# A change to a kernel

A Trainium2 kernel in raw Bass. Each change is traced through the code before it is run; then its result is given, and at the end why.

## The inputs

From the reference program:

~~~python
kernel_name = 'mk_prb_d1_jaxref_r4_4993da'
_drawn_inputs = setup_inputs
def setup_inputs(seed: int=0):
    np.random.seed(seed)
    _w = jnp.asarray
    def _L0_attn_setup():
        import jax, jax.numpy as jnp
        import numpy as np
        EMBED_DIM = 256
        NUM_HEADS = 16
        HEAD_DIM = EMBED_DIM // NUM_HEADS
        LN_EPS = 1e-05
        def _layernorm(x, g, b):
            mu = jnp.mean(x, axis=-1, keepdims=True)
            var = jnp.mean(jnp.square(x - mu), axis=-1, keepdims=True)
            return (x - mu) * jax.lax.rsqrt(var + LN_EPS) * g + b
        key = jax.random.key(seed)
        ks = jax.random.split(key, 5)
        N, L, C = (32, 577, EMBED_DIM)
        x = jax.random.normal(ks[0], (N, L, C), dtype=jnp.float32)
        ln1_g = jnp.ones((C,), dtype=jnp.float32)
        ln1_b = jnp.zeros((C,), dtype=jnp.float32)
        w_in = jax.random.normal(ks[1], (3 * C, C), dtype=jnp.float32) * C ** (-0.5)
        b_in = jax.random.normal(ks[2], (3 * C,), dtype=jnp.float32) * 0.02
        w_out = jax.random.normal(ks[3], (C, C), dtype=jnp.float32) * C ** (-0.5)
        b_out = jax.random.normal(ks[4], (C,), dtype=jnp.float32) * 0.02
        return {'x': x, 'ln1_g': ln1_g, 'ln1_b': ln1_b, 'w_in': w_in, 'b_in': b_in, 'w_out': w_out, 'b_out': b_out}
    _L0_attn_in = _L0_attn_setup()
    def _L0_ffn_setup():
        import jax, jax.numpy as jnp
        import numpy as np
        EMB = 256
        FF = 4 * EMB
        def _ternary(w):
            scale = jnp.maximum(jnp.mean(jnp.abs(w)), 1e-08)
            w_t = jnp.clip(jnp.round(w / scale), -1.0, 1.0)
            return w + jax.lax.stop_gradient(w_t - w)
        key = jax.random.key(seed)
        kx, k1, k2, kb1, kb2 = jax.random.split(key, 5)
        x = jax.random.normal(kx, (4, 512, EMB), dtype=jnp.float32)
        lim1 = 1.0 / np.sqrt(EMB)
        lim2 = 1.0 / np.sqrt(FF)
        W1 = jax.random.uniform(k1, (FF, EMB), jnp.float32, -lim1, lim1)
        b1 = jax.random.uniform(kb1, (FF,), jnp.float32, -lim1, lim1)
        W2 = jax.random.uniform(k2, (EMB, FF), jnp.float32, -lim2, lim2)
        b2 = jax.random.uniform(kb2, (EMB,), jnp.float32, -lim2, lim2)
        return {'x': x, 'W1': W1, 'b1': b1, 'W2': W2, 'b2': b2}
    _L0_ffn_in = _L0_ffn_setup()
    _d = {'L0_attn_x': _L0_attn_in['x'], 'L0_attn_ln1_g': _L0_attn_in['ln1_g'], 'L0_attn_ln1_b': _L0_attn_in['ln1_b'], 'L0_attn_w_in': _L0_attn_in['w_in'], 'L0_attn_b_in': _L0_attn_in['b_in'], 'L0_attn_w_out': _L0_attn_in['w_out'], 'L0_attn_b_out': _L0_attn_in['b_out'], 'L0_ffn_W1': _L0_ffn_in['W1'], 'L0_ffn_b1': _L0_ffn_in['b1'], 'L0_ffn_W2': _L0_ffn_in['W2'], 'L0_ffn_b2': _L0_ffn_in['b2']}
    _x0 = _d['L0_attn_x']
    _d['L0_attn_x'] = jax.random.normal(jax.random.fold_in(jax.random.key(seed), 1), (2, 2048, 256), dtype=_x0.dtype)
    del _x0
    return _d
def setup_inputs(seed=0):
    import zlib
    import numpy as np
    out = dict(_drawn_inputs(seed))
    spreads = {'L0_attn_ln1_g': (1.0, 0.6), 'L0_attn_ln1_b': (0.0, 0.8)}
    factors = {'L0_attn_w_in': 8.0,
     'L0_attn_b_in': 8.0,
     'L0_attn_w_out': 8.0,
     'L0_attn_b_out': 64.0,
     'L0_ffn_b1': 25.32,
     'L0_ffn_b2': 64.0}
    for name, (base, spread) in spreads.items():
        noise = np.random.default_rng([zlib.crc32(name.encode()), seed]).standard_normal(out[name].shape)
        drawn = base * np.exp(spread * noise) if base else spread * noise
        out[name] = jnp.asarray(drawn.astype(out[name].dtype))
    for name, factor in factors.items():
        out[name] = (out[name] * factor).astype(out[name].dtype)
    return out
~~~

## The kernel

This version passes the check below. Parts that the changes do not touch are left out, as marked.

~~~python
from contextlib import ExitStack
import concourse.bass as bass
from concourse import mybir
F32 = mybir.dt.float32
F16 = mybir.dt.float16
I32 = mybir.dt.int32
ALU = mybir.AluOpType
ACT = mybir.ActivationFunctionType
AX = mybir.AxisListType
ds = bass.ds
P = 128
EPS = 1e-5
BANK = 512
ROT = 3
ROWS = 48
KROWS = 50
TILE = 64
TOP = 2.0 ** 12
SHIFT = 2.0 ** 15
EXPONENT = 0x7F800000
XS = 256.0
HTOP = 2.0 ** 14
AHEAD = 2
STEPS = 4
WARM = 16
PERIOD = "BBAPBBAPBBAPBBAP"
def wait(eng, sem, value):
    if not isinstance(value, int) or value > 0:
        eng.wait_ge(sem, value)
def attention_ffn(nc, x, cols, rows, w_qv, w_o, w_1, w_2, ident, out):
    NB, L, C = x.shape
    FF = w_1.shape[1] // (C // P)
    D = 16
    H = C // D
    NH = NB * H
    KC = C // P
    KF = FF // P
    NBLK = L // P
    NCH = L // BANK
    TG = BANK // P
    NT = NB * L // P
    NG = NT // TG
    HC = P // D
    NPER = NBLK // 2
    NA = NBLK * (NCH // 2)
    NE = NBLK * NCH
    W = 2 * BANK
    HALF = BANK // 2
    SCALE = 1.0 / float(D) ** 0.5
# ... lines 50 to 52 left out
    q_dram = nc.dram_tensor("q_parts", (2, C, NB * L), F16, kind="Internal").ap()
    o_dram = nc.dram_tensor("o_heads", (NH, NCH, 2 * D, BANK), F32, kind="Internal").ap()
    r_dram = nc.dram_tensor("o_recip", (NH, NCH, BANK), F32, kind="Internal").ap()
    ctx = ExitStack()
    with ctx:
        def sb(name, shape, dt=F32):
            return ctx.enter_context(nc.sbuf_tensor(name, shape, dt))
        def sem(name):
            return ctx.enter_context(nc.semaphore(name))
# ... lines 62 to 84 left out
        nhalf = sb("nhalf", [P, 2])
        expo = sb("minus_half", [P, 2, TG])
        gabs = sb("g_abs", [P, KC])
        babs = sb("b_abs", [P, KC])
# ... lines 89 to 96 left out
        unsig = sb("sigma_inverse", [P, 1])
        esc = sb("exp_scale", [P, 1])
        hs = sb("hidden_scale", [P, 1])
        hu = sb("hidden_unscale", [P, 1])
        vsc = sb("v_scale", [P, 1])
        vun = sb("v_unscale", [P, 1])
        gq_col = sb("sigma_g", [P, KC])
        gv_col = sb("v_scale_g", [P, KC])
        bqe_col = sb("bq_with_b", [P, KC])
        sbq_col = sb("sigma_bq", [P, KC])
        bv2 = sb("scaled_bv", [P, 2, C])
        bv_abs = sb("bv_abs", [P, C])
        bq_abs = sb("bq_abs", [P, C])
        ready = sb("table_ready", [P, 1])
        bv_sum = sb("bv_with_b", [P, C])
        vbound_row = sb("v_bound_row", [P, C])
        obound = sb("out_bound", [P, 1])
        ofloor = sb("out_floor", [P, 1])
        oinv = sb("out_floor_inverse", [P, 1])
        osc = sb("wo_scale", [P, 1])
        yun = sb("y_unscale", [P, 1])
        xn = sb("xn", [P, TG, C])
        zn = sb("zn", [P, TG, C])
        stats = sb("stats", [P, TG, 6])
        mv = sb("mean_var", [P, TG, 2])
        carrier = sb("wait_carrier", [P, 1])
        veps = sb("var_eps", [P, 2, TG])
        rstd = sb("rstd", [P, 2, TG])
        x1 = sb("x1", [P, KC, BANK], F16)
        x2 = sb("x2", [P, KC, BANK], F16)
        z1 = sb("z1", [P, KC, BANK], F16)
        z2 = sb("z2", [P, KC, BANK], F16)
        scr = sb("weight_scratch", [P, 4, BANK])
        below_sb = sb("below_half", [P, 4, BANK])
        wl = sb("wo_last", [P, C + 1])
        r_last = sb("recip_last", [P, NBLK])
        qp = sb("q_split", [P, KC, 2, BANK], F16)
        hid = sb("hidden", [P, KF, BANK])
        below = below_sb[:, :, :].rearrange("p i n -> p (i n)")
        scratch = [scr[:, n, :].rearrange("p (k c) -> p k c", k=KC) for n in range(4)]
        absq, absv, wqs, wvs = scratch
        wos, abso = absq, absv
        hp = [w[:, :].bitcast(F16).rearrange("p (f n) -> p f n", f=KF) for w in (w1, w2)]
        resid = sb("resid", [P, NT, C])
        v_all = sb("v_all", [P, NT, C])
        key = [sb(f"key{i}", [P, L], F16) for i in range(ROT)]
        qry = [sb(f"qry{i}", [P, L], F16) for i in range(ROT)]
        vst = sb("v_ones", [P, NBLK, 2 * D])
        prob = [w1, w2]
        part_max = [sb(f"part_max{i}", [P, NBLK, 2]) for i in range(2)]
        neg_max = sb("neg_max", [P, NBLK])
        max_rest = sb("max_rest", [P, NBLK])
        unit = sb("shift_unit", [P, NBLK])
        max_split = sb("max_split", [P, 2, NBLK], F16)
        max_rows = sb("max_rows", [2 * NBLK, P], F16)
        o_sb = sb("o_evacuated", [P, BANK])
        def flat(t):
            return t[:, :, :].rearrange("p a b -> p (a b)")
        def f32(t, n):
            return flat(t).bitcast(F32)[:, n * BANK:(n + 1) * BANK]
        pieces = [(0, H), (H, H + HC), (H + HC, NH - 1)]
        spread = [t[:, :, :, :].rearrange("p a b c -> p (a b c)").bitcast(F32) for t in (wqp, wvp)] + [wq.rearrange("p k c -> p (k c)")]
        shapes = [((h1 - h0) * L // n, n) for (h0, h1), n in zip(pieces, (2 * P, P, P))]
        sums = [t[0:r, 0:n] for t, (r, n) in zip(spread, shapes)]
        rsum = [t[0:r, 2 * P:2 * P + n] for t, (r, n) in zip(spread, shapes)]
        NT0 = KC * NCH
        NTILE = NT0 + NCH
        HR = P - D
        o_tile = [below_sb[:, n, :] for n in range(4)]
        r_tile = [scr[:, n, :] for n in range(4)]
        o_rest = [flat(t)[0:HR, n * BANK:(n + 1) * BANK] for t in (xn, zn) for n in range(2)]
        r_rest = [f32(t, n)[0:HR, :] for t in (w1t, w2t) for n in range(2)]
        on = [hid[:, n, :].bitcast(F16).rearrange("p (s n) -> p s n", s=2) for n in range(NT0)] + [x1, x2, z1, z2]
        on_rest = [scr[0:HR, n, :].bitcast(F16).rearrange("p (s n) -> p s n", s=2) for n in range(NCH)]
        o_last = [qp[:, k, :, :].rearrange("p s n -> p (s n)").bitcast(F32) for k in range(2)]
        def o_parts(g, k):
            if g < NCH:
                return on[KC * g + k]
            return on_rest[g - NCH] if k else on[NT0 + g - NCH]
        ps = ctx.enter_context(nc.psum_tensor("ps", [P, 8 * BANK], F32))
        def bank(b, n=1):
            return ps[:, b * BANK:(b + n) * BANK]
# ... lines 179 to 190 left out
        py = [bank(2), bank(3)]
# ... lines 192 to 221 left out
        s_q = sem("q_psum")
        s_qa = sem("q_part1")
        s_q2 = sem("q_part2")
        s_qs = sem("q_stored")
        s_v = sem("v_psum")
        s_vd = sem("v_done")
        s_h = sem("hidden_psum")
        s_g = sem("gelu_done")
        s_h1 = sem("hidden_part1")
        s_h2 = sem("hidden_part2")
        s_f = sem("ffn_psum")
        s_ra = sem("resid_ffn_added")
        s_lh = sem("first_half_loaded")
        s_ld = [sem(f"head_loaded{i}") for i in range(ROT)]
        s_a = sem("pass_a")
        s_r = sem("row_max")
        s_m = sem("max_dve")
        s_mp = sem("max_split_pool")
        s_mt = sem("max_transposed")
        s_mc = sem("max_copied")
        s_mr = sem("max_rows_in_place")
        s_b = sem("pass_b")
        s_e = sem("exp_done")
        s_vs = sem("v_staged")
        s_pv = sem("pv_done")
        s_o = sem("o_evacuated")
        s_os = sem("o_stored")
        s_wl = sem("wo_last_loaded")
        s_wz = sem("wo_last_zeroed")
        s_oa = sem("wo_abs")
        s_ob = sem("out_bound_psum")
        s_od = sem("out_scale")
        s_ow = sem("wo_scaled")
        s_op = sem("wo_part2")
        s_sl = sem("sums_loaded")
        s_rc = sem("recip_done")
        s_rw = sem("recip_stored")
        s_ol = [sem(f"o_pair_loaded{i}") for i in range(2)]
        s_on = sem("o_normalised")
        s_kl = [sem(f"o_rest_loaded{j}") for j in range(NCH)]
        s_kp = sem("o_rest_parts")
        s_kn = sem("o_rest_normalised")
        s_y = sem("y_psum")
        s_yd = sem("y_added")
        s_yl = sem("y_last_psum")
        s_lr = sem("last_recip")
        s_ld2 = sem("y_last_added")
        s_out = sem("out_stored")
        BETWEEN = (0, 1, 3, 5)
        BETWEEN_LAST = (1, 2, 3, 4, 5, 6)
        ROWS_AT = (2, 1, 1, 0)
        ROWS_AT_LAST = (2, 2, 2, 0)
        EARLY = 6
        HALF_GROUPS = NG // NB // 2
        HALF_STEPS = NBLK // 2
        assert HALF_STEPS + len(BETWEEN) * (NG - 1 - NG // NB) + EARLY + len(BETWEEN_LAST) == NA
        assert HALF_STEPS == len(BETWEEN) * HALF_GROUPS
        def row_step(h, a):
            if h:
                return a // 2, a % 2
            if a < HALF_STEPS:
                return a, 0
            if a < 2 * HALF_STEPS:
                return a - HALF_STEPS, 1
            return a // 2, a % 2
        def tile(c):
            return TILE * (c % 2)
        def a_step(eng, h, v, a):
            pair = pa[a % 2]
            wait(eng, s_r, NA * h + a - 1)
            blk, side = row_step(h, a)
            for j in range(2):
                c = 2 * side + j
                r = tile(c)
                mm = eng.matmul(pair[:, j * BANK:(j + 1) * BANK], key[v][r:r + ROWS, blk * P:(blk + 1) * P],
                                qry[v][r:r + ROWS, c * BANK:(c + 1) * BANK], start=True, stop=True)
            mm.then_inc(s_a, 1)
        MAX_AT = 56
        EVAC_AT = 4
        TURNS = NE + 1
        assert ROT * TURNS % len(pb) == 0
        def ring_bank(k, i, last):
            return pb[(TURNS * k + i + (i >= MAX_AT and not last)) % len(pb)]
        def max_bank(k):
            return pb[(TURNS * ((k + ROT - 1) % ROT) + MAX_AT) % len(pb)][:, 0:P // 2].bitcast(F16)
        def max_transpose(eng, h, k):
            eng.wait_ge(s_mp, 2 * h + 2)
            wait(eng, s_e, NE * (h - 1) + MAX_AT - len(pb) + 1)
            eng.transpose(max_bank(k)[0:2 * NBLK, 0:P], max_split[:, :, :].rearrange("p s k -> p (s k)"), idh[:, :]).then_inc(s_mt, 1)
        def pv_half(eng, h, kb, x):
# ... lines 312 to 314 left out
            if x == 0 or whole:
# ... lines 316 to 318 left out
                if kb == 0:
                    wait(eng, s_o, h)
            c0, c1 = (0, BANK) if whole else (x * HALF, (x + 1) * HALF)
            for c in range(NCH):
                mm = eng.matmul(pv[32 * c:32 * c + 2 * D, c0:c1], vst[:, kb, :],
                                prob[kb % 2][:, c * BANK + c0:c * BANK + c1], start=(kb == 0), stop=(kb == NBLK - 1 and x == 1))
            if x:
                mm.then_inc(s_pv, 1)
        def b_chunk(eng, h, v, kb, c):
# ... lines 328 to 332 left out
            elif MAX_AT <= i < MAX_AT + len(pb) - 1:
                eng.wait_ge(s_e, NE * h + i - len(pb) + 2)
            else:
                wait(eng, s_e, NE * h + i - len(pb) + 1)
            r = tile(c)
            eng.matmul(ring_bank(v, i, False), key[v][r:r + KROWS, kb * P:(kb + 1) * P],
                       qry[v][r:r + KROWS, c * BANK:(c + 1) * BANK], start=True, stop=True).then_inc(s_b, 1)
        def pe_head(eng, j, k):
# ... lines 341 to 344 left out
            for q in range(NPER):
                steps = iter([(1 if q + AHEAD < NPER else 2, STEPS * ((q + AHEAD) % NPER) + n) for n in range(STEPS)])
                for what in PERIOD:
                    if what == "B":
# ... lines 349 to 352 left out
                    elif what == "P":
# ... lines 354 to 357 left out
                        kb, x = kb + x, 1 - x
                    else:
                        ahead, a = next(steps)
                        if left >= ahead:
# ... lines 362 to 364 left out
        def last_at(n):
            return [m for m in range(NBLK) if min(m // TG * TG + TG + 1 + m % TG, NBLK) == n]
        def last_chunk(eng, i):
            h, v = NH - 1, (NH - 1) % ROT
            kb, c = i % NBLK, i // NBLK
            if i == 0:
                eng.wait_ge(s_mr, 32 * (h + 1))
            eng.wait_ge(s_e, NE * h + i - len(pb) + 1)
            r = tile(i)
            eng.matmul(ring_bank(v, i, True), key[v][r:r + KROWS, kb * P:(kb + 1) * P],
                       qry[v][r:r + KROWS, c * BANK:(c + 1) * BANK], start=True, stop=True).then_inc(s_b, 1)
        def pv_block(eng, n):
            h, c, k0 = NH - 1, n // TG, n % TG * NCH
            eng.wait_ge(s_e, NE * h + NCH * (n + 1))
            if n == 0 or n == 2:
                eng.wait_ge(s_vs, 2 * h + 1 + n // 2)
            if k0 == 0:
                eng.wait_ge(s_o, h + max(0, c - 1))
            for j in range(NCH):
                mm = eng.matmul(pv_last[c % 2][32 * j:32 * j + 2 * D, :], vst[:, k0 + j, :],
                                prob[n % 2][:, j * BANK:(j + 1) * BANK], start=(k0 == 0), stop=(k0 == NBLK - NCH))
            mm.then_inc(s_pv, 1)
        def project(eng, n, j):
            g, t = n // 2, 2 * (n % 2) + j
            if j == 0:
                if n == 0:
                    eng.wait_ge(s_op, 1)
                if g < NCH:
                    eng.wait_ge(s_on, 3 * KC * (g + 1))
                else:
                    eng.wait_ge(s_on, 3 * (NT0 + g - NCH + 1))
                    eng.wait_ge(s_kn, g - NCH + 1)
                wait(eng, s_yd, n - 1)
            terms = [(k, a, b) for k in range(KC) for a, b in ((0, 0), (1, 0), (0, 1))]
            for m, (k, a, b) in enumerate(terms):
                rows = HR if g >= NCH and k else P
                mm = eng.matmul(py[n % 2][:, j * C:(j + 1) * C], o_parts(g, k)[0:rows, a, t * P:(t + 1) * P],
                                wop[0:rows, b, k, :], start=(m == 0), stop=(m == len(terms) - 1))
            if j:
                mm.then_inc(s_y, 1)
        def project_last(eng, m):
            c, t = m // TG, m % TG
            eng.wait_ge(s_o, NH + c)
            if m < 3 * TG:
                wait(eng, s_ld2, m)
            eng.matmul(pl[m][:, 0:C + 1], o_last[c % 2][:, t * P:(t + 1) * P], wl[:, :], start=True, stop=True).then_inc(s_yl, 1)
        def pe_last(eng):
            eng.wait_ge(s_r, NA * NH)
            eng.wait_ge(s_wl, 16 * 2 * NCH)
            for n in range(NBLK):
                for j in range(2):
                    last_chunk(eng, NCH * n + j)
                if n:
                    pv_block(eng, n - 1)
                else:
                    for x in range(2):
                        pv_half(eng, NH - 2, NBLK - 1, x)
                for j in range(2, NCH):
                    last_chunk(eng, NCH * n + j)
                for j in range(2):
                    project(eng, n, j)
                for m in last_at(n):
                    project_last(eng, m)
            pv_block(eng, NBLK - 1)
            for m in last_at(NBLK):
                project_last(eng, m)
        NPC = 4
        block = ctx.enter_context(nc.Block())
        @block.sync
        def _(sp):
            def load_x(g):
                sp.dma_start(resid[:, g * TG:(g + 1) * TG, :], x_v[g]).then_inc(s_x[g], 16)
            load_x(0)
            sp.dma_start(wqv[:, :, :, :].rearrange("p i k c -> p (i k c)"), w_qv).then_inc(s_wqv, 16)
            sp.dma_start(w2[:, :], w_2).then_inc(s_w[1], 16)
            load_x(1)
            sp.dma_start(wo[:, :, :].rearrange("p k c -> p (k c)"), w_o).then_inc(s_wo, 16)
            for g in range(2, NG):
                load_x(g)
            sp.wait_ge(s_pc, NPC)
            pads = [(k, r) for k in key for r in (ROWS, TILE + ROWS)]
            for k, r in pads[1:]:
                sp.dma_start(k[r:r + 2, :], key[0][ROWS:KROWS, :]).then_inc(s_pad, 16)
            sp.wait_ge(s_wz, 1)
            sp.wait_ge(s_sg, 8)
            for j in range(NCH):
                sp.dma_start(wl[32 * j:32 * j + D, 0:C], w_o[P - D:P, (KC - 1) * C:KC * C]).then_inc(s_wl, 16)
                sp.dma_start(wl[32 * j + D:32 * j + D + 1, C:C + 1], vsc[0:1, 0:1]).then_inc(s_wl, 16)
            def store_q(g):
                sp.wait_ge(s_q2, KC * (g + 1))
                for k in range(KC):
                    sp.dma_start(q_dram[:, k * P:(k + 1) * P, g * BANK:(g + 1) * BANK].rearrange("s p n -> p s n"),
                                 qp[:, k, :, :]).then_inc(s_qs, 16)
            def load_columns(h, v, c0, n, s):
                b, hh = h // H, h % H
                src = q_dram[:, ds(hh * D, D), ds(b * L + c0, n)]
                k, q = key[v][:, c0:c0 + n], qry[v][:, c0:c0 + n]
                for r in (0, TILE):
                    sp.dma_start(k[r:r + 2 * D, :], src).then_inc(s, 16)
                    sp.dma_start(k[r + 2 * D:r + 3 * D, :], src[0]).then_inc(s, 16)
                    sp.dma_start(q[r:r + 2 * D, :], src[0:1].to_broadcast((2, D, n))).then_inc(s, 16)
                    sp.dma_start(q[r + 2 * D:r + 3 * D, :], src[1]).then_inc(s, 16)
            def load_head(h, v):
                load_columns(h, v, 0, L, s_ld[v])
            def max_rows_in(h, v):
                sp.wait_ge(s_mc, h + 1)
                for r in (0, TILE):
                    sp.dma_start(qry[v][r + ROWS:r + KROWS, :].rearrange("s (k p) -> s k p", p=P), max_rows[:, :]).then_inc(s_mr, 16)
            def store_o(h):
                sp.wait_ge(s_o, h + 1)
                sp.dma_start(o_dram[h].rearrange("c r n -> (c r) n"), o_sb[:, :]).then_inc(s_os, 16)
            sp.wait_ge(s_pad, 16 * (2 * ROT - 1))
            for g in range(HALF_GROUPS):
                store_q(g)
            sp.wait_ge(s_qs, 16 * KC * HALF_GROUPS)
            load_columns(0, 0, 0, L // 2, s_lh)
            for g in range(HALF_GROUPS, NG // NB):
                store_q(g)
            sp.wait_ge(s_qs, 16 * KC * NG // NB)
            load_columns(0, 0, L // 2, L // 2, s_ld[0])
            for h in range(1, ROT):
                load_head(h, h)
            for g in range(NG // NB, NG):
                store_q(g)
            sp.wait_ge(s_qs, 16 * KC * NG)
            max_rows_in(0, 0)
            max_rows_in(1, 1)
            def sums_in(n):
                h0, h1 = pieces[n]
                sp.wait_ge(s_os, 16 * h1)
                sp.dma_start(sums[n], o_dram[h0:h1, :, D, :].rearrange("h c n -> (h c) n")).then_inc(s_sl, 16)
            def recip_out(n):
                h0, h1 = pieces[n]
                sp.wait_ge(s_rc, n + 1)
                sp.dma_start(r_dram[h0:h1].rearrange("h c n -> (h c) n"), rsum[n]).then_inc(s_rw, 16)
            def load_pair(j):
                sp.wait_ge(s_rw, 16 if KC * j < NT0 else 32)
                wait(sp, s_on, 3 * 2 * (j - 1))
                for n in range(2 * j, 2 * j + 2):
                    h0, c = (n % KC * HC, n // KC) if n < NT0 else (H, n - NT0)
                    sp.dma_start(o_tile[n % 4], o_dram[h0:h0 + HC, c, 0:D, :]).then_inc(s_ol[j % 2], 16)
                    sp.dma_start(r_tile[n % 4],
                                 r_dram[h0:h0 + HC, c:c + 1, :].to_broadcast((HC, D, BANK))).then_inc(s_ol[j % 2], 16)
            def load_rest(j, t, src):
                sp.dma_start(t, src).then_inc(s_kl[j], 16)
            PIECE_AT = {H + 1: 0, H + HC + 1: 1}
            PAIR_AT = {H + 4 + j: j for j in range(NT0 // 2)}
            PAIR_AT.update({H + HC + 4 + j: NT0 // 2 + j for j in range((NTILE - NT0) // 2)})
            for h in range(1, NH):
                if h + 2 < NH:
                    sp.wait_ge(s_b, NE * h)
                    load_head(h + 2, (h + 2) % ROT)
                store_o(h - 1)
                if h + 1 < NH:
                    max_rows_in(h + 1, (h + 1) % ROT)
                if h in PIECE_AT:
                    sums_in(PIECE_AT[h])
                if h - 2 in PIECE_AT:
                    recip_out(PIECE_AT[h - 2])
                if h in PAIR_AT:
                    load_pair(PAIR_AT[h])
            sums_in(2)
            recip_out(2)
            h0 = H + HC
            for j in range(NCH):
                load_rest(j, o_rest[j], o_dram[h0:NH - 1, j, 0:D, :])
                if j == 0:
                    sp.wait_ge(s_rw, 16 * 3)
                load_rest(j, r_rest[j], r_dram[h0:NH - 1, j:j + 1, :].to_broadcast((NH - 1 - h0, D, BANK)))
            for g in range(NG):
                rows = [(0, TG)] if g + 1 < NG else [(t, t + 1) for t in range(TG)]
                sp.wait_ge(s_yd, 2 * (g + 1))
                for t0, t1 in rows:
                    wait(sp, s_ld2, TG * (g - NCH) + t1 if g >= NCH else 0)
                    sp.dma_start(out_v[g][:, t0:t1, :], resid[:, g * TG + t0:g * TG + t1, :]).then_inc(s_out, 16)
            sp.wait_ge(s_out, 16 * (NG - 1 + TG))
        @block.gpsimd
        def _(pool):
            sets = [(expo[:, :, :], -0.5), (vst[:, :, :], 1.0), (unit[:, :], 1.0 / SHIFT),
                    (key[0][TILE // 2:TILE, :], SHIFT)]
            for n, (dst, value) in enumerate(sets):
                pool.memset(dst, value).then_inc(s_pc, 1)
                pool.wait_ge(s_pc, n + 1)
            pool.memset(wl[:, :], 0.0).then_inc(s_wz, 1)
            def rsqrt(g):
                pool.wait_ge(s_ln, 4 * g + 3)
                pool.tensor_tensor(rstd[:, :, :], veps[:, :, :], expo[:, :, :], ALU.pow).then_inc(s_rs, 1)
            rsqrt(0)
            pool.wait_ge(s_row, 16)
            pool.tensor_tensor(bias_row[:, :], bo_row, b2_row, ALU.add).then_inc(s_row, 1)
            for g in range(1, NG):
                rsqrt(g)
            def add_bias(g):
                pool.wait_ge(s_ra, 2 * (g + 1))
                for t in range(g * TG, (g + 1) * TG):
                    last = pool.tensor_tensor(resid[:, t, :], resid[:, t, :], bias_row[:, :], ALU.add)
                last.then_inc(s_xb, 1)
            def stage(h, n):
                b, hh = h // H, h % H
                k0 = n * NBLK // 2
                pool.tensor_copy(vst[:, k0:k0 + NBLK // 2, 0:D],
                                 v_all[:, ds(b * NBLK + k0, NBLK // 2), ds(hh * D, D)]).then_inc(s_vs, 1)
            def split_max(h):
                pool.wait_ge(s_m, h + 1)
                wait(pool, s_mt, h)
                pool.tensor_tensor(max_split[:, 0, :], neg_max[:, :], unit[:, :], ALU.mult)
                pool.tensor_tensor(max_rest[:, :], neg_max[:, :], unit[:, :], ALU.mult).then_inc(s_mp, 1)
                pool.wait_ge(s_mp, 2 * h + 1)
                pool.tensor_tensor(max_split[:, 1, :], max_rest[:, :], max_split[:, 0, :], ALU.subtract).then_inc(s_mp, 1)
            pool.wait_ge(s_vd, 2 * NG // NB)
            stage(0, 0)
            stage(0, 1)
            split_max(0)
            pool.wait_ge(s_row, 17)
            for g in range(NG):
                add_bias(g)
            pool.wait_ge(s_vd, 2 * NG)
            def normalise(j):
                pool.wait_ge(s_ol[j % 2], 64 * (j // 2 + 1))
                for n in range(2 * j, 2 * j + 2):
                    o = o_tile[n % 4]
                    pool.tensor_tensor(o, o, r_tile[n % 4], ALU.mult).then_inc(s_on, 1)
                    pool.wait_ge(s_on, 3 * n + 1)
                    pool.tensor_copy(on[n][:, 0, :], o).then_inc(s_on, 1)
                    pool.wait_ge(s_on, 3 * n + 2)
                    pool.tensor_tensor(on[n][:, 1, :], o, on[n][:, 0, :], ALU.subtract).then_inc(s_on, 1)
            PAIR_AT = {H + 5 + j: j for j in range(NT0 // 2)}
            PAIR_AT.update({H + HC + 5 + j: NT0 // 2 + j for j in range((NTILE - NT0) // 2)})
            for h in range(1, NH):
                pool.wait_ge(s_pv, NBLK * h - NBLK // 2)
                stage(h, 0)
                split_max(h)
                pool.wait_ge(s_pv, NBLK * h)
                stage(h, 1)
                if h in PAIR_AT:
                    normalise(PAIR_AT[h])
        @block.vector
        def _(dve):
            dve.memset(ones[:, :], 1.0).then_inc(s_c, 1)
            def ternary(j, src, dst):
                n = 4 * j
                dve.wait_ge(s_wp, j + 1)
                dve.tensor_scalar(thr[:, j:j + 1], total[j], 1.0 / (FF * C), 1e-8,
                                  ALU.mult, ALU.max).then_inc(s_wd, 1)
                dve.wait_ge(s_wd, n + 1)
                dve.tensor_scalar(half[:, j:j + 1], thr[:, j:j + 1], 0.5, None, ALU.mult)
                dve.tensor_scalar(nhalf[:, j:j + 1], thr[:, j:j + 1], -0.5, None, ALU.mult).then_inc(s_wd, 1)
                dve.wait_ge(s_wd, n + 2)
                dve.tensor_scalar(below, src[:, :], nhalf[:, j:j + 1], None, ALU.is_lt).then_inc(s_wd, 1)
                dve.wait_ge(s_wd, n + 3)
                dve.scalar_tensor_tensor(out=dst[:, :, :].rearrange("p k n -> p (k n)"), in0=src[:, :],
                                         scalar=half[:, j:j + 1], in1=below, op0=ALU.is_gt,
                                         op1=ALU.subtract).then_inc(s_wd, 1)
            def stats_of(g):
                x = resid[:, g * TG:(g + 1) * TG, :]
                dve.wait_ge(s_x[g], 16)
                for t in range(TG):
                    last = dve.bn_stats(stats[:, t, :], x[:, t, :])
                last.then_inc(s_ln, 1)
                dve.wait_ge(s_ln, 4 * g + 1)
                dve.memset(carrier[:, :], 0.0)
                for t in range(TG):
                    last = dve.bn_aggr(mv[:, t, :], stats[:, t, :])
                last.then_inc(s_ln, 1)
                dve.wait_ge(s_ln, 4 * g + 2)
                wait(dve, s_rs, g)
                dve.tensor_scalar(veps[:, 0, :], mv[:, :, 1], EPS, None, ALU.add)
                dve.tensor_scalar(veps[:, 1, :], mv[:, :, 1], 1.0 + EPS, EPS * EPS, ALU.mult, ALU.add).then_inc(s_ln, 1)
            def norm(g):
                x = resid[:, g * TG:(g + 1) * TG, :]
                wait(dve, s_tr, g)
                dve.wait_ge(s_rs, g + 1)
                for n, dst in enumerate((xn, zn)):
                    for t in range(TG):
                        last = dve.tensor_scalar(dst[:, t, :], x[:, t, :], mv[:, t, 0:1], rstd[:, n, t:t + 1],
                                                 ALU.subtract, ALU.mult)
                last.then_inc(s_ln, 1)
            def second_parts(g):
                dve.wait_ge(s_tr, g + 1)
                if g == 0:
                    z_parts(g)
                for k in range(KC):
                    dve.wait_ge(s_x1, KC * g + k + 1)
                    dve.scalar_tensor_tensor(out=x2[:, k, :], in0=tr_x[k], scalar=XS, in1=x1[:, k, :],
                                             op0=ALU.mult, op1=ALU.subtract).then_inc(s_x2, 1)
                if g:
                    z_parts(g)
            def z_parts(g):
                for k in range(KC):
                    dve.wait_ge(s_z1, KC * g + k + 1)
                    dve.tensor_tensor(z2[:, k, :], tr_z[k], z1[:, k, :], ALU.subtract).then_inc(s_z, 1)
            def q_split(g):
                wait(dve, s_qs, 16 * KC * g)
                for k in range(KC):
                    dve.wait_ge(s_qa, KC * g + k + 1)
                    dve.scalar_tensor_tensor(out=qp[:, k, 1, :], in0=pq[k], scalar=sbq_col[:, k:k + 1], in1=qp[:, k, 0, :],
                                             op0=ALU.add, op1=ALU.subtract).then_inc(s_q2, 1)
            def value(g, j):
                dve.wait_ge(s_v, 2 * g + j + 1)
                dve.tensor_tensor(v_all[:, g * TG + 2 * j:g * TG + 2 * j + 2, :],
                                  pq[j].rearrange("p (t c) -> p t c", c=C), bv2[:, :, :], ALU.add).then_inc(s_vd, 1)
            def add_ffn(g, j):
                r = resid[:, g * TG + 2 * j:g * TG + 2 * j + 2, :]
                dve.wait_ge(s_f, 2 * g + j + 1)
                dve.scalar_tensor_tensor(out=r, in0=pf[j].rearrange("p (t c) -> p t c", c=C), scalar=hu[:, 0:1], in1=r,
                                         op0=ALU.mult, op1=ALU.add).then_inc(s_ra, 1)
            def reach_of_q():
                dve.wait_ge(s_abs, 1)
                dve.tensor_tensor(reach[:, :], gabs[:, :], babs[:, :], ALU.add).then_inc(s_sg, 1)
                dve.wait_ge(s_sg, 1)
                for k in range(KC):
                    dve.tensor_scalar(b_rep[:, k, :], ones[:, :], b_col[:, k:k + 1], None, ALU.mult)
                    last = dve.tensor_scalar(reach_rep[:, k, :], ones[:, :], reach[:, k:k + 1], None, ALU.mult)
                last.then_inc(s_sg, 1)
            def sigma():
# ... lines 680 to 694 left out
                dve.wait_ge(s_sg, 6)
                dve.reciprocal(inv2[:, :], floor2[:, :])
                dve.tensor_scalar(hu[:, :], floor2[:, 1:2], 1.0 / HTOP, None, ALU.mult)
                dve.tensor_scalar(vun[:, :], floor2[:, 2:3], 1.0 / HTOP, None, ALU.mult)
# ... lines 699 to 710 left out
            def out_scale():
# ... lines 712 to 718 left out
                dve.wait_ge(s_od, 3)
                dve.reciprocal(oinv[:, :], ofloor[:, :])
                dve.tensor_scalar(yun[:, :], ofloor[:, :], vun[:, 0:1], 1.0 / HTOP, ALU.mult, ALU.mult).then_inc(s_od, 1)
                dve.wait_ge(s_od, 4)
                dve.tensor_scalar(osc[:, :], oinv[:, :], HTOP, None, ALU.mult).then_inc(s_od, 1)
            def results(g, rows=None):
                for i in range(KF // 2):
                    if rows:
                        rows((ROWS_AT_LAST if g == NG - 1 else ROWS_AT)[i])
                    if i == KF // 2 - 1:
                        if g == NG - 1:
# ... lines 730 to 737 left out
            def max_step(h, a):
                if a == 0:
                    wait(dve, s_m, h - 1)
                dve.wait_ge(s_a, NA * h + a + 1)
                blk, side = row_step(h, a)
                dve.tensor_reduce(part_max[h % 2][:, blk, side:side + 1], pa[a % 2], AX.X, ALU.max).then_inc(s_r, 1)
            def split_max(h):
                dve.wait_ge(s_r, NA * (h + 1))
                wait(dve, s_mp, 2 * h)
                dve.tensor_reduce(neg_max[:, :], part_max[h % 2][:, :, :], AX.X, ALU.max, negate=True).then_inc(s_m, 1)
# ... lines 748 to 758 left out
            q_split(0)
            norm(1)
            dve.wait_ge(s_id, 16)
            dve.tensor_copy(idh[:, :], idf[:, :]).then_inc(s_idh, 1)
            ternary(1, w2, w2t)
            out_scale()
            results(0)
            steps = iter([(0, a) for a in range(NA)] + [(1, a) for a in range(STEPS * AHEAD)])
            def first_rows(n):
                for _ in range(n):
                    max_step(*next(steps))
            for g in range(1, NG - 1):
                second_parts(g)
                stats_of(g + 1)
                value(g - 1, 1)
                if g == 1:
                    dve.wait_ge(s_ow, KC + 1)
                    dve.tensor_tensor(wop[:, 1, :, :], wos, wop[:, 0, :, :], ALU.subtract).then_inc(s_op, 1)
                norm(g + 1)
                for j in range(2):
                    add_ffn(g - 1, j)
                q_split(g)
                results(g, first_rows if g >= HALF_GROUPS else None)
            g = NG - 1
            second_parts(g)
            value(g - 1, 1)
            add_ffn(g - 1, 0)
            first_rows(EARLY)
            add_ffn(g - 1, 1)
            q_split(g)
            results(g, first_rows)
            value(g, 1)
            first_rows(STEPS * AHEAD // 2)
            add_ffn(g, 0)
            first_rows(STEPS * AHEAD // 2)
            add_ffn(g, 1)
            def recip(n):
                dve.wait_ge(s_sl, 16 * (n + 1))
                dve.reciprocal(rsum[n], sums[n]).then_inc(s_rc, 1)
            for h in range(1, NH):
                for a in range(STEPS * AHEAD if h == 1 else 0, NA):
                    max_step(h, a)
                    if a == 0:
                        split_max(h - 1)
                if h in (H + 3, H + HC + 3):
                    recip(0 if h < H + HC else 1)
            split_max(NH - 1)
            def add_y(n, lasts):
                r = resid[:, 2 * n:2 * n + 2, :]
                dve.wait_ge(s_y, n + 1)
                dve.wait_ge(s_xb, n // 2 + 1)
                wait(dve, s_ld2, lasts)
                dve.scalar_tensor_tensor(out=r, in0=py[n % 2].rearrange("p (t c) -> p t c", c=C), scalar=yun[:, 0:1], in1=r,
                                         op0=ALU.mult, op1=ALU.add).then_inc(s_yd, 1)
            def normalise_rest(j):
                o = o_rest[j]
                dve.wait_ge(s_kl[j], 32)
                dve.wait_ge(s_on, 3 * NTILE)
                dve.tensor_tensor(o, o, r_rest[j], ALU.mult).then_inc(s_kp, 1)
                dve.wait_ge(s_kp, 2 * j + 1)
                dve.tensor_copy(on_rest[j][:, 0, :], o).then_inc(s_kp, 1)
                dve.wait_ge(s_kp, 2 * j + 2)
                dve.tensor_tensor(on_rest[j][:, 1, :], o, on_rest[j][:, 0, :], ALU.subtract).then_inc(s_kn, 1)
            def add_last(m, adds):
                dve.wait_ge(s_yl, m + 1)
                dve.reciprocal(r_last[:, m:m + 1], pl[m][:, C:C + 1]).then_inc(s_lr, 1)
                dve.wait_ge(s_lr, m + 1)
                dve.wait_ge(s_yd, adds)
                r = resid[:, NT // NB + m, :]
                dve.scalar_tensor_tensor(out=r, in0=pl[m][:, 0:C], scalar=r_last[:, m:m + 1], in1=r,
                                         op0=ALU.mult, op1=ALU.add).then_inc(s_ld2, 1)
            lasts = 0
            for n in range(NBLK):
                add_y(n, lasts)
                if n == 0:
                    recip(2)
                if NCH <= n < 2 * NCH:
                    normalise_rest(n - NCH)
                for m in last_at(n):
                    add_last(m, n + 1)
                    lasts += 1
            for m in last_at(NBLK):
                add_last(m, NBLK)
        @block.scalar
        def _(act):
            act.dma_start(idf[:, :], ident).then_inc(s_id, 16)
            act.dma_start(col[:, :], cols).then_inc(s_col, 16)
            act.dma_start(w1[:, :], w_1).then_inc(s_w[0], 16)
            act.dma_start(row[:, :, :].rearrange("p n c -> p (n c)"), rows.to_broadcast((P, 4 * C))).then_inc(s_row, 16)
            act.wait_ge(s_c, 1)
            act.activation(ready[:, :], ones[:, 0:1], ACT.Gelu)
            def abs_sum(j, w):
                act.wait_ge(s_w[j], 16)
                act.activation(hid[:, KF // 2 * j:KF // 2 * (j + 1), :].rearrange("p f n -> p (f n)"), w[:, :], ACT.Abs,
                               accum_out=wabs[:, j:j + 1]).then_inc(s_wa, 1)
            act.wait_ge(s_col, 16)
            act.activation(gabs[:, :], g_col, ACT.Abs, scale=float(C) ** 0.5)
            act.activation(babs[:, :], b_col, ACT.Abs)
            act.activation(b1abs[:, 0:KF], b1_col, ACT.Abs, accum_out=b1abs[:, KF:KF + 1]).then_inc(s_abs, 1)
            act.wait_ge(s_wqv, 16)
            act.activation(absq, wq, ACT.Abs)
            act.activation(absv, wv, ACT.Abs).then_inc(s_abs, 1)
            act.wait_ge(s_row, 16)
            act.activation(bv_abs[:, :], bv_row, ACT.Abs)
            act.activation(bq_abs[:, :], bq_row, ACT.Abs).then_inc(s_abs, 1)
            abs_sum(0, w1)
            def scaled(w, col, out, part, s):
                for k in range(KC):
                    act.activation(out[:, k, :], w[:, k, :], ACT.Identity, scale=col[:, k:k + 1]).then_inc(s, 1)
                act.wait_ge(s, KC)
                act.activation(part[:, 0, :, :], out, ACT.Copy).then_inc(s, 1)
            def group(g, first):
                act.wait_ge(s_tr, g + 1)
# ... lines 872 to 877 left out
                if first:
# ... lines 879 to 883 left out
                    act.activation(abso, wo[:, :, :], ACT.Abs).then_inc(s_oa, 1)
                else:
                    if g == 1:
                        act.wait_ge(s_od, 5)
# ... lines 888 to 909 left out
            def evacuate(h):
                act.wait_ge(s_pv, NBLK * (h + 1))
                wait(act, s_os, 16 * h)
                act.activation(o_sb[:, :], pv, ACT.Copy).then_inc(s_o, 1)
            def copy_max(h, k):
                act.wait_ge(s_mt, h + 1)
                wait(act, s_mr, 32 * h)
                act.activation(max_rows[:, :], max_bank(k)[0:2 * NBLK, 0:P], ACT.Copy).then_inc(s_mc, 1)
            def evacuate_last(c):
                act.wait_ge(s_pv, NBLK * (NH - 1) + TG * (c + 1))
                wait(act, s_yl, TG * (c - 1))
                act.activation(o_last[c % 2], pv_last[c % 2], ACT.Copy).then_inc(s_o, 1)
# ... lines 922 to 943 left out
        def _(pe):
            def ffn_down(g, t, between=None):
                for f in range(KF):
                    for i in range(2):
                        mm = pe.matmul(pf[t // 2][:, (t % 2) * C:(t % 2 + 1) * C], hp[i][:, f, t * P:(t + 1) * P],
                                       w2t[:, f, :], start=(f == 0 and i == 0), stop=(f == KF - 1 and i == 1))
                    if f == KF - 1 and t % 2:
                        mm.then_inc(s_f, 1)
                    if between and f % 2:
                        between()
            def abs_total(j):
                pe.wait_ge(s_wa, j + 1)
                pe.matmul(total[j], ones[:, :], wabs[:, j:j + 1], start=True, stop=True).then_inc(s_wp, 1)
            def part_products(out, rows, cols, n):
                terms = [(k, i, j) for k in range(KC) for i, j in ((0, 0), (0, 1), (1, 0))]
                for m, (k, i, j) in enumerate(terms):
                    mm = pe.matmul(out, rows(k, i, j), cols(k, i, j), start=(m == 0), stop=(m == len(terms) - 1))
                return mm
            zp = (z1, z2)
            def values(g, j):
                if g == 0:
                    pe.wait_ge(s_wvp, 1)
                pe.wait_ge(s_q2, KC * g + j + 1)
                for t in range(2 * j, 2 * j + 2):
                    mm = part_products(pq[j][:, (t % 2) * C:(t % 2 + 1) * C],
                                       lambda k, i, n: zp[n][:, k, t * P:(t + 1) * P],
                                       lambda k, i, n: wvp[:, i, k, :], C)
                mm.then_inc(s_v, 1)
            def step_count(g):
                return len(BETWEEN) * (min(max(0, g - HALF_GROUPS), HALF_GROUPS) + max(0, g - NG // NB))
            def group(g, between=None, between_down=None):
# ... lines 975 to 987 left out
                if first:
                    abs_total(0)
                    pe.wait_ge(s_wqp, 1)
                    pe.wait_ge(s_sg, 9)
                else:
                    values(g - 1, 1)
                    pe.wait_ge(s_h2, KF // 2 * g)
                    for t in range(TG):
                        ffn_down(g - 1, t, between_down if t >= TG // 2 else None)
                wait(pe, s_vd, 2 * g)
                pe.wait_ge(s_z, KC * (g + 1))
# ... lines 999 to 1005 left out
                for f in range(KF):
                    if f < 2:
                        wait(pe, s_ra, 2 * (g - 1) + f + 1)
                    else:
                        pe.wait_ge(s_g, KF * g + f - 1)
                    for k in range(KC):
                        for i, part in enumerate((x1, x2)):
                            mm = pe.matmul(pf[f % 2], w1t[:, k, f * P:(f + 1) * P], part[:, k, :],
                                           start=(k == 0 and i == 0), stop=(k == KC - 1 and i == 1))
                    mm.then_inc(s_h, 1)
# ... lines 1016 to 1021 left out
                    if f == 3:
                        values(g, 0)
                    if between and f in (BETWEEN_LAST if g == NG - 1 else BETWEEN):
                        between()
            pe.wait_ge(s_c, 1)
# ... lines 1027 to 1040 left out
            def first_a():
                h, a = next(steps, (None, None))
                if h is None:
                    return
                if h == 0 and a == 0:
                    pe.wait_ge(s_lh, 128)
                elif a == (HALF_STEPS if h == 0 else 0):
                    pe.wait_ge(s_ld[h], 128)
                a_step(pe, h, h, a)
            def first_a_early(calls=iter(range(TG * KF // 4))):
                n = next(calls)
                if n == 0:
                    pe.wait_ge(s_z, KC * NG)
                    pe.wait_ge(s_x2, KC * NG)
                if n < EARLY:
                    first_a()
            for g in range(1, NG - 1):
                if g == NG // NB:
                    pe.wait_ge(s_pad, 16 * (2 * ROT - 1))
                group(g, first_a if g >= HALF_GROUPS else None)
            group(NG - 1, first_a, first_a_early)
            values(NG - 1, 1)
            pe.wait_ge(s_h2, KF // 2 * NG)
            def second_a(calls=iter(range(TG * KF // 2))):
                if next(calls) % 2 == 0:
                    first_a()
# ... lines 1067 to 1077 left out
def kernel(L0_attn_x, L0_attn_ln1_g, L0_attn_ln1_b, L0_attn_w_in, L0_attn_b_in, L0_attn_w_out, L0_attn_b_out,
# ... lines 1079 to 1083 left out
    def array(a):
        return np.ascontiguousarray(np.asarray(a))
    def columns(v):
        return array(np.asarray(v).reshape(-1, P).T)
    w_in, b_in = np.asarray(L0_attn_w_in), np.asarray(L0_attn_b_in)
    def by_rows(w):
        return array(np.asarray(w).T.reshape(-1, P, w.shape[0]).transpose(1, 0, 2).reshape(P, -1))
# ... lines 1091 to 1099 left out
    args = [nc.dram_tensor(f"in_{n}", a.shape, mybir.dt.from_np(a.dtype), kind="ExternalInput").ap()
            for n, a in arrays.items()]
    out = nc.dram_tensor("out", tuple(L0_attn_x.shape), F32, kind="ExternalOutput").ap()
# ... lines 1103 to 1106 left out
~~~

## The check

Each version is built for the chip and then run in the instruction-level simulator with its race detector on. The run must end, and the outputs must be finite and agree with the reference within bounds. A version can fail by a data race, a semaphore race, a deadlock, NaN or inf, wrong values, a read of memory that it has not written, or a refusal by the build. The simulator fills memory that was never written with NaN and refuses most reads of bytes that still belong to an earlier tile.

## Change 1, to the kernel above

~~~diff
--- before.py
+++ after.py
@@ -130,6 +130,7 @@
         below_sb = sb("below_half", [P, 4, BANK])
         wl = sb("wo_last", [P, C + 1])
         r_last = sb("recip_last", [P, NBLK])
+        minus = sb("minus_one", [P, P // 2])
         qp = sb("q_split", [P, KC, 2, BANK], F16)
         hid = sb("hidden", [P, KF, BANK])
         below = below_sb[:, :, :].rearrange("p i n -> p (i n)")
@@ -255,6 +256,7 @@
         s_op = sem("wo_part2")
         s_sl = sem("sums_loaded")
         s_rc = sem("recip_done")
+        s_rp = sem("recip_pool")
         s_rw = sem("recip_stored")
         s_ol = [sem(f"o_pair_loaded{i}") for i in range(2)]
         s_on = sem("o_normalised")
@@ -428,7 +430,13 @@
             pv_block(eng, NBLK - 1)
             for m in last_at(NBLK):
                 project_last(eng, m)
-        NPC = 4
+        NPC = 5
+        RECIP_PARTS = [4, 2]
+        RECIP_AT = {H + 1 + n: (0, n) for n in range(4)}
+        RECIP_AT.update({H + HC + 1 + n: (1, n) for n in range(2)})
+        PIECE_OUT = {H + 5: 0, H + HC + 3: 1}
+        PAIR_IN = {H + 6 + j: j for j in range(NT0 // 2)}
+        PAIR_IN.update({H + HC + 4 + j: NT0 // 2 + j for j in range((NTILE - NT0) // 2)})
         block = ctx.enter_context(nc.Block())
         @block.sync
         def _(sp):
@@ -495,7 +503,7 @@
                 sp.dma_start(sums[n], o_dram[h0:h1, :, D, :].rearrange("h c n -> (h c) n")).then_inc(s_sl, 16)
             def recip_out(n):
                 h0, h1 = pieces[n]
-                sp.wait_ge(s_rc, n + 1)
+                sp.wait_ge(s_rc if n == 2 else s_rp, 1 if n == 2 else sum(RECIP_PARTS[:n + 1]))
                 sp.dma_start(r_dram[h0:h1].rearrange("h c n -> (h c) n"), rsum[n]).then_inc(s_rw, 16)
             def load_pair(j):
                 sp.wait_ge(s_rw, 16 if KC * j < NT0 else 32)
@@ -508,8 +516,6 @@
             def load_rest(j, t, src):
                 sp.dma_start(t, src).then_inc(s_kl[j], 16)
             PIECE_AT = {H + 1: 0, H + HC + 1: 1}
-            PAIR_AT = {H + 4 + j: j for j in range(NT0 // 2)}
-            PAIR_AT.update({H + HC + 4 + j: NT0 // 2 + j for j in range((NTILE - NT0) // 2)})
             for h in range(1, NH):
                 if h + 2 < NH:
                     sp.wait_ge(s_b, NE * h)
@@ -519,10 +525,10 @@
                     max_rows_in(h + 1, (h + 1) % ROT)
                 if h in PIECE_AT:
                     sums_in(PIECE_AT[h])
-                if h - 2 in PIECE_AT:
-                    recip_out(PIECE_AT[h - 2])
-                if h in PAIR_AT:
-                    load_pair(PAIR_AT[h])
+                if h in PIECE_OUT:
+                    recip_out(PIECE_OUT[h])
+                if h in PAIR_IN:
+                    load_pair(PAIR_IN[h])
             sums_in(2)
             recip_out(2)
             h0 = H + HC
@@ -540,7 +546,7 @@
             sp.wait_ge(s_out, 16 * (NG - 1 + TG))
         @block.gpsimd
         def _(pool):
-            sets = [(expo[:, :, :], -0.5), (vst[:, :, :], 1.0), (unit[:, :], 1.0 / SHIFT),
+            sets = [(minus[:, :], -1.0), (expo[:, :, :], -0.5), (vst[:, :, :], 1.0), (unit[:, :], 1.0 / SHIFT),
                     (key[0][TILE // 2:TILE, :], SHIFT)]
             for n, (dst, value) in enumerate(sets):
                 pool.memset(dst, value).then_inc(s_pc, 1)
@@ -588,16 +594,21 @@
                     pool.tensor_copy(on[n][:, 0, :], o).then_inc(s_on, 1)
                     pool.wait_ge(s_on, 3 * n + 2)
                     pool.tensor_tensor(on[n][:, 1, :], o, on[n][:, 0, :], ALU.subtract).then_inc(s_on, 1)
-            PAIR_AT = {H + 5 + j: j for j in range(NT0 // 2)}
-            PAIR_AT.update({H + HC + 5 + j: NT0 // 2 + j for j in range((NTILE - NT0) // 2)})
+            def recip(n, part):
+                c0 = part * P // 2
+                pool.wait_ge(s_sl, 16 * (n + 1))
+                pool.tensor_tensor(rsum[n][:, c0:c0 + P // 2], sums[n][:, c0:c0 + P // 2], minus[0:shapes[n][0], :],
+                                   ALU.pow).then_inc(s_rp, 1)
             for h in range(1, NH):
                 pool.wait_ge(s_pv, NBLK * h - NBLK // 2)
                 stage(h, 0)
                 split_max(h)
                 pool.wait_ge(s_pv, NBLK * h)
                 stage(h, 1)
-                if h in PAIR_AT:
-                    normalise(PAIR_AT[h])
+                if h in RECIP_AT:
+                    recip(*RECIP_AT[h])
+                if h - 1 in PAIR_IN:
+                    normalise(PAIR_IN[h - 1])
         @block.vector
         def _(dve):
             dve.memset(ones[:, :], 1.0).then_inc(s_c, 1)
@@ -792,16 +803,11 @@
             add_ffn(g, 0)
             first_rows(STEPS * AHEAD // 2)
             add_ffn(g, 1)
-            def recip(n):
-                dve.wait_ge(s_sl, 16 * (n + 1))
-                dve.reciprocal(rsum[n], sums[n]).then_inc(s_rc, 1)
             for h in range(1, NH):
                 for a in range(STEPS * AHEAD if h == 1 else 0, NA):
                     max_step(h, a)
                     if a == 0:
                         split_max(h - 1)
-                if h in (H + 3, H + HC + 3):
-                    recip(0 if h < H + HC else 1)
             split_max(NH - 1)
             def add_y(n, lasts):
                 r = resid[:, 2 * n:2 * n + 2, :]
@@ -831,7 +837,8 @@
             for n in range(NBLK):
                 add_y(n, lasts)
                 if n == 0:
-                    recip(2)
+                    dve.wait_ge(s_sl, 16 * 3)
+                    dve.reciprocal(rsum[2], sums[2]).then_inc(s_rc, 1)
                 if NCH <= n < 2 * NCH:
                     normalise_rest(n - NCH)
                 for m in last_at(n):
~~~

### Trace

1. The diff, in order.
- `minus`: a new SBUF tensor [128, 64] fp32, 256 bytes a partition.
- `s_rp`: a new semaphore, the count of GpSimd reciprocals.
- `NPC` goes from 4 to 5. `RECIP_PARTS`, `RECIP_AT`, `PIECE_OUT` and `PAIR_IN` are new tables.
- Sync `recip_out(n)`: waits on `s_rp` for n = 0, 1 and on `s_rc` for n = 2.
- Sync loop: the old `PAIR_AT` goes. `recip_out` and `load_pair` follow `PIECE_OUT` and `PAIR_IN`.
- GpSimd: one more memset at the head of `sets`. A new `recip(n, part)` writes `rsum[n]` from `sums[n]`, called under `RECIP_AT`. `normalise` follows `h - 1 in PAIR_IN`.
- Vector: `recip` for n = 0, 1 is removed; n = 2 is written inline after `add_y(0)`.

2. Constants. NB = 2, L = 2048, C = 256, D = 16 give H = 16, NH = 32, KC = 2, KF = 8, NBLK = 16, NCH = 4, HC = 8, NT0 = 8, NTILE = 12. `pieces` is (0,16), (16,24), (24,31); `shapes` is (128,256), (128,128), (112,128). `RECIP_AT` is {17:(0,0), 18:(0,1), 19:(0,2), 20:(0,3), 25:(1,0), 26:(1,1)}. `PIECE_OUT` is {21:0, 27:1}. `PAIR_IN` is {22..25: 0..3, 28, 29: 4, 5}.

3. Memsets. Does the count of `s_pc` agree? `sets` now has five entries, each adding 1 and waiting for n + 1, and sync waits for 5. The pad loads therefore still follow the `key[0]` memset, now the fifth. `minus` is complete at count 1, long before the first pow. Closed by `pool.wait_ge(s_pc, n + 1)`.

4. Operands of the new pow. Parts 0 to 3 take columns 0:64, 64:128, 128:192, 192:256 of piece 0, and parts 0, 1 cover 128 columns of piece 1. `minus[0:shapes[n][0], :]` is 128 × 64, the same shape as both slices. All are in SBUF, so the ban on GpSimd reaching PSUM is not touched. `rsum` starts at column 256 and `sums[0]` ends at 256, so they do not overlap. The softmax sums are positive, so x to the power −1 is finite. Legal and in bounds.

5. `s_rp`. Each call adds 1; `sum(RECIP_PARTS[:1])` is 4 and `[:2]` gives 6. `recip_out(0)` waits for 4 and `recip_out(1)` for 6. Only GpSimd adds to it. On the vector side `s_rc` now has one increment, and `recip_out(2)` waits for 1. The counts agree.

6. The removed vector waits on `s_sl` for n = 0, 1: did anything else on that queue rest on them? The later vector instruction waits for 48, covering all three loads. `s_sl` reaches 48 only when every sums DMA has landed. Closed by `dve.wait_ge(s_sl, 16 * 3)`.

7. `normalise` at its new place. For j = 0 sync issues `load_pair(0)` in its trip h = 22, and GpSimd runs `normalise(0)` in trip 23. Can GpSimd's wait hold back something that sync needs before the load? Sync's trip 22 first runs `max_rows_in(23)`, which needs `s_mc` ≥ 24. That comes from `copy_max(23)`, which waits for `s_mt` ≥ 24, and `max_transpose` for head 23 waits for `s_mp` ≥ 48. GpSimd's `split_max(23)` makes 48 in trip 23, ahead of `normalise(0)`. The one-trip lag closes it.

8. The same question for `recip`, which has no such lag. GpSimd's trip h = 17 runs `stage(17, 0)`, `split_max(17)`, `stage(17, 1)` and then `recip(0, 0)`. Its first act is `pool.wait_ge(s_sl, 16 * (n + 1))`, that is `s_sl` ≥ 16.

9. Who raises `s_sl` to 16? Only `sums_in(0)`, and `PIECE_AT = {H + 1: 0, H + HC + 1: 1}` puts it in sync's trip h = 17. In that trip the order is `load_head(19)`, `store_o(16)`, then `if h + 1 < NH: max_rows_in(h + 1, (h + 1) % ROT)`, and only after it `if h in PIECE_AT: sums_in(PIECE_AT[h])`. So `max_rows_in(18, 0)` stands before the load.

10. `max_rows_in(18)` begins with `sp.wait_ge(s_mc, h + 1)`, so `s_mc` ≥ 19. `copy_max` adds 1 a head, and for head 18 it waits for `s_mt` ≥ 19. The transpose for head 18 waits with `eng.wait_ge(s_mp, 2 * h + 2)`, so `s_mp` ≥ 38.

11. Value of `s_mp` where GpSimd stands. `split_max(0)` leaves 2 and each later call adds 2, from the `neg_max * unit` pair and the subtract. After `split_max(17)` the count is 36. The next two increments are in `split_max(18)`, in GpSimd's trip 18, behind `recip(0, 0)` on the same queue. The Trainium skill states the GpSimd queue as strict FIFO, so an instruction behind a blocked wait cannot get past it.

12. Is there another source for 38, or another way for `s_sl` to rise? The printed `.then_inc(s_mp, 1)` are the two in `split_max`. The printed `.then_inc(s_sl, 16)` is the one in `sums_in`. The callers of `max_transpose` and `copy_max` are in left-out lines (`pe_head`, the scalar loop), but the printed bodies tie head 18 to 38 and to 19. Calling them elsewhere does not lower those values.

13. The cycle: GpSimd waits for `s_sl` 16; sync cannot issue that load until `s_mc` is 19; the scalar engine cannot copy until `s_mt` is 19; the tensor engine cannot transpose until `s_mp` is 38; GpSimd cannot reach `split_max(18)`. No timing of DMAs opens it.

14. Was the removed vector form free of this? Its `recip(0)` stood at h = H + 3 = 19, after the `max_step`s of head 19. Sync's trip 17 needs only head 18's maxima, whose vector `split_max(18)` runs in vector trip 19 at a = 0, before that `recip`. The two-trip lag made it sound; the new placement keeps none.

15. Remaining places. At h = 25 `recip(1, 0)` has the same fault: `sums_in(1)` in sync's trip 25 follows `max_rows_in(26)`, which needs `split_max(26)`. `recip(0, 1)` to `recip(0, 3)` would pass at once with `s_sl` at 16. `recip_out(0)` in sync trip 21 follows GpSimd's trip 20. `s_os` ≥ 256 before `sums_in(0)` is ordered, since `store_o(16)` needs `evacuate(16)`, which itself waits for `s_os` 256.

16. Forecast. The new counts, shapes and operands agree, and no unordered access was found. The fault met first, on every schedule, is the closed ring of waits at head 17, before any reciprocal is written. The run is expected to stop with the queues waiting on each other.

Verdict before the run: it deadlocks (chance of passing: 3 in 100).

### Result

The version deadlocked.

~~~text
DeadlockException: Deadlock detected!
simulate(): machine quiescent with 19 timeline(s) still parked — deadlock:
  core 0 I-17237: parked on SemWait { wait: SyncWait { sync_type: semaphore, id: 156, ant_name: Some("max_split_pool"), wait_mode: sem_ge_imm, wait_value: Some(38), wait_reg: None }, receive_overhead_ns: 12 }
  core 0 I-2922: parked on SemWait { wait: SyncWait { sync_type: semaphore, id: 153, ant_name: Some("pass_a"), wait_mode: sem_ge_imm, wait_value: Some(613), wait_reg: None }, receive_overhead_ns: 7 }
  core 0 I-381: parked on SemWait { wait: SyncWait { sync_type: semaphore, id: 158, ant_name: Some("max_copied"), wait_mode: sem_ge_imm, wait_value: Some(19), wait_reg: None }, receive_overhead_ns: 0 }
[cut]
~~~

## Trying a fix

Steps 8 to 13 found this ring: `max_split_pool` waits for 38 and `max_copied` for 19, both head 18's values. Step 15 names the same slip at h = 25. Each `recip` must follow the `split_max` that sync needs before `sums_in`; one trip later in `RECIP_AT` supplies that.

~~~diff
--- before.py
+++ after.py
@@ -433,6 +433,6 @@
         NPC = 5
         RECIP_PARTS = [4, 2]
-        RECIP_AT = {H + 1 + n: (0, n) for n in range(4)}
-        RECIP_AT.update({H + HC + 1 + n: (1, n) for n in range(2)})
+        RECIP_AT = {H + 2 + n: (0, n) for n in range(4)}
+        RECIP_AT.update({H + HC + 2 + n: (1, n) for n in range(2)})
         PIECE_OUT = {H + 5: 0, H + HC + 3: 1}
         PAIR_IN = {H + 6 + j: j for j in range(NT0 // 2)}
~~~

Trips 18 and 26 run `split_max(18)` and `split_max(26)` before their first `recip`, so sync can issue both sums loads. The last parts fall in trips 21 and 27; `recip_out` there follows `max_rows_in(22)` and `max_rows_in(28)`, whose GpSimd work comes after them, so no ring forms. Counts stay 4 and 6. Trip 26 now holds `recip(1, 0)` and `normalise(3)`, both fed by sync's trip 25. A fault hidden behind the deadlock, such as the fp32 pow, is the remaining risk. Chance of passing: 88 in 100.

The patched version passed the check.

The run confirms that the shifted `RECIP_AT` ends in a correct result; the patched version was not run on a chip. The patch cures the fault in both places, heads 17 and 25, and keeps the reciprocals of pieces 0 and 1 on GpSimd. The `H + HC + 2 + n` line was not tested alone. The patch gives up one trip of distance: `recip_out(0)` and `recip_out(1)` now need parts that GpSimd computes in the same-numbered trips, 21 and 27.

## Why change 1 failed

The rule comes from the code's waits and from the Trainium skill's PSUM page: GpSimd's queue is strict FIFO, so a wait there must not need anything that stands behind it. Before the change the vector engine's `recip(0)` ran at `H + 3`, after its own `split_max(18)`, and no wait of it stood on GpSimd's queue. A chip would hang too (not run).

The trace in hindsight. The forecast was right. Steps 8 to 11 decided it: they hold when recounted. Step 12 met left-out callers of `max_transpose` and `copy_max`; the parked wait on `max_split_pool` settles that doubt. The second fault of step 15, `recip(1, 0)` at head 25, is confirmed by the code, not by the failing run, which stopped earlier; the patched version has that call at head 26, behind `split_max(26)`.

To carry over. When work that waits on a DMA moves to another engine's in-order queue, follow what the queue issuing that DMA waits for first, and check that none of it comes from an instruction behind the moved wait.
